# A change to a kernel

A Trainium2 kernel in raw Bass. Each change is traced through the code before it is run; then its result is given, and at the end why.

## The inputs

From the reference program:

~~~python
kernel_name = 'mk_gnn_preln_d2_gnn_r32_f59db1'
~~~

The reference program's inputs, by name, type and shape:

~~~text
x: float32 [3125, 48]
src: int32 [103125]
dst: int32 [103125]
edge_attr_48: float32 [103125, 48]
L0_gnn_eps: float32 [1]
L1_gnn_theta_w: float32 [48, 48]
L1_gnn_theta_b: float32 [48]
L1_gnn_phi_w: float32 [48, 48]
L1_gnn_phi_b: float32 [48]
~~~

## The kernel

This version passes the check below. Parts that the changes do not touch are left out, as marked.

~~~python
from contextlib import ExitStack
import concourse.bass as bass
from concourse import mybir
P = 128
ALU = mybir.AluOpType
ACT = mybir.ActivationFunctionType
F32 = mybir.dt.float32
F16 = mybir.dt.float16
BF16 = mybir.dt.bfloat16
I32 = mybir.dt.int32
AX_X = mybir.AxisListType.X
BIG = 3.0e38
LN_EPS = 1e-5
def gnn_two_layer_kernel(nc, x, src, src_cols, dst, edge_attr, eps, theta_t, theta_b, phi_t, phi_b, out):
    N, D = x.shape
    E = src.shape[0]
    COLS = -(-E // P)
    LAST = E - (P - 1) * COLS
    T = 31
    CHUNKS = COLS // T
    PAIRS = CHUNKS // 2
    A = -(-N // P)
    NT = N - (A - 1) * P
    FULL = (LAST // T) // 2
    assert COLS == CHUNKS * T and CHUNKS == 2 * PAIRS and FULL == PAIRS - 1 and 0 < LAST < COLS
    PB = 8
    TBL = 4
    Q = ((12, 12), (12, 12))
    G = tuple(tuple(T - q for q in pair) for pair in Q)
    QMAX = max(q for pair in Q for q in pair)
    SPLITS = 3
    H = -(-A // 2)
    BANK = 4
    BANKS = 3
    def odd_rows(q):
        return q // (q & -q)
    assert all(odd_rows(q) > 1 for pair in Q for q in pair) and QMAX <= BANK * BANKS and H * P <= 2048
    GROUPS = [(0, 5), (5, 9), (9, H)]
    NG = len(GROUPS)
    HALF = COLS // 2
    A2 = 2 * H
    assert A <= CHUNKS <= A2
    WHOLE = A // PB * PB
    NODES = [(a, a + PB) for a in range(0, WHOLE - PB, PB)]
    NODES += [(a, min(a + TBL, A)) for a in range(WHOLE - PB, A, TBL)]
    table_d = [nc.dram_tensor(f"table{L}_d", (A * P, D), F32) for L in range(2)]
    key_d = nc.dram_tensor("key_d", (COLS * P,), F16)
    scan_d = [nc.dram_tensor(f"scan{L}_d", (P * COLS, D), F32) for L in range(2)]
    with ExitStack() as ctx:
        def sb(name, shape, dt=F32):
            return ctx.enter_context(nc.sbuf_tensor(name, shape, dt))
        def psum(name, shape):
            return ctx.enter_context(nc.psum_tensor(name, shape, F32))
        def sem(name):
            return ctx.enter_context(nc.semaphore(name))
        dst_i = sb("dst_i", [P, COLS], I32)
        src_i = sb("src_i", [P, COLS], I32)
        same = sb("same", [P, COLS])
        penalty = sb("penalty", [P, COLS])
        dst_lo = sb("dst_lo", [P, COLS], BF16)
        dst_hi = sb("dst_hi", [P, COLS], BF16)
        mask = sb("mask", [P, COLS, 2], BF16)
        idx = [sb(f"idx{s}", [P, T], I32) for s in range(2)]
        gat = [sb(f"gat{s}", [P, G[0][s], D]) for s in range(2)]
        attr = [sb(f"attr{s}", [P, T, D]) for s in range(2)]
        msg = sb("msg", [P, D, T + 1])
        keep = sb("keep", [P, D, T + 1])
        state = [sb(f"state{s}", [P, D, T + 1]) for s in range(2)]
# ... lines 69 to 72 left out
        parts = sb("parts", [P, H, SPLITS, 2 * D], BF16)
        picked = sb("picked", [P, QMAX, 2, D])
        xin = sb("xin", [P, A, D])
        cen = sb("cen", [P, 2 * H, D])
        hid = sb("hid", [P, 2 * H, D])
        val = sb("val", [P, A, D])
        atab = sb("atab", [P, 2 * H, D])
        nstat = sb("nstat", [P, 4, A])
        hT = [sb(f"hT{g}", [65, PB * P]) for g in range(2)]
        wcat = sb("wcat", [65, 2 * D])
        eps_t = sb("eps_t", [P, 1])
        rowsel = sb("rowsel", [P, A2 * P], BF16)
        fixsel = sb("fixsel", [P, A2 * P])
        iota_f = sb("iota_f", [P, P])
        pidx = sb("pidx", [P, 1])
        ident = sb("ident", [P, P])
        shift = sb("shift", [P, P])
        wrap = sb("wrap", [P, P])
        pidx_b = sb("pidx_b", [P, 1], BF16)
        negj = sb("negj", [P, 1])
        node = sb("node", [P, A2])
        signs = sb("signs", [P, 2, A2])
        signed = sb("signed", [P, HALF], BF16)
        rowno = sb("rowno", [P, A2])
        last = sb("last", [P, 1])
        cum = sb("cum", [P, A])
        scratch = sb("scratch", [P, A])
# ... lines 100 to 104 left out
        through = [sb(f"through{L}", [P, D]) for L in range(2)]
# ... lines 106 to 110 left out
        fixpen = sb("fixpen", [P, A])
        banks = psum("banks", [P, 8, 512])
        ps_gat = [banks[:, BANKS * s:BANKS * (s + 1), :] for s in range(2)]
        ps_row, ps_small = banks[:, 6, :], banks[:, 7, :]
        ps_fix, ps_hT, ps_tab = banks[:, 0:4, :], banks[:, 4:6, :], banks[:, 6:8, :]
        edges_in = sem("edges_in")
        x_in = sem("x_in")
        cols_in = sem("cols_in")
        key_out = sem("key_out")
        key_in = [[sem(f"key_in{L}{s}") for s in range(2)] for L in range(2)]
        small_in = sem("small_in")
        w_in = sem("w_in")
        attr_in = [sem(f"attr_in{s}") for s in range(2)]
        table_out = [sem(f"table_out{L}") for L in range(2)]
        gathered = [[sem(f"gathered{L}{s}") for s in range(2)] for L in range(2)]
        stored = [[sem(f"stored{L}{s}") for s in range(2)] for L in range(2)]
        ends_in = [[sem(f"ends_in{L}{g}") for g in range(len(NODES))] for L in range(2)]
        out_done = sem("out_done")
        pads_set = sem("pads_set")
# ... lines 130 to 133 left out
        consts_ready = sem("consts_ready")
        var_ready = sem("var_ready")
        std_ready = sem("std_ready")
        table_ready = [sem(f"table_ready{L}") for L in range(2)]
        idx_ready = [sem(f"idx_ready{L}") for L in range(2)]
        summed = [sem(f"summed{L}") for L in range(2)]
        keys_made = sem("keys_made")
        key_ready = [sem(f"key_ready{L}") for L in range(2)]
        onehot_ready = [sem(f"onehot_ready{L}") for L in range(2)]
        groups_done = [sem(f"groups_done{L}") for L in range(2)]
        psum_read = [sem(f"psum_read{L}") for L in range(2)]
        half_summed = sem("half_summed")
        part_cast = [sem(f"part_cast{L}") for L in range(2)]
        rest_ready = [sem(f"rest_ready{L}") for L in range(2)]
        rowsel_ready = sem("rowsel_ready")
        row_mm = sem("row_mm")
        row_read = sem("row_read")
        cum_ready = sem("cum_ready")
        msg_ready = [sem(f"msg_ready{L}") for L in range(2)]
# ... lines 153 to 163 left out
        hid_ready = sem("hid_ready")
        hT_mm = sem("hT_mm")
        hT_copied = sem("hT_copied")
        tab_mm = sem("tab_mm")
        tab_copied = sem("tab_copied")
        out_ready = sem("out_ready")
        chunk_begun = sem("chunk_begun")
        dve_step = sem("dve_step")
        block = ctx.enter_context(nc.Block())
        dst_rows = dst[0:(P - 1) * COLS].rearrange("(p t) -> p t", p=P - 1)
        attr_head = edge_attr[0:(P - 1) * COLS, :].rearrange("(p t) f -> p (t f)", p=P - 1)
        attr_full = bass.AP(edge_attr.tensor, 0, [[COLS * D, P], [1, LAST * D]])
        def full_cols(v):
            return bass.AP(v.tensor, 0, [[COLS, P], [1, LAST]])
        def scan_rows(L):
            return scan_d[L].ap().rearrange("(p t) f -> p (t f)", p=P)
        def node_rows(v):
            return v[0:(A - 1) * P, :].rearrange("(a b) f -> b a f", b=P)
        def key_view(L, s):
            rows_ = odd_rows(Q[L][s])
            w = Q[L][s] * P // rows_
            return keyb[s][:, 0:rows_ * (w + 2)].rearrange("p (r c) -> p r c", c=w + 2)[:, :, 0:w]
        def pair_view(tile, a, b):
            return tile[:, a:b + b % 2, :].rearrange("p (h z) f -> p h (z f)", z=2)
        @block.sync
        def _(sp):
            sp.dma_start(xin[:, 0:A - 1, :], node_rows(x)).then_inc(x_in, 16)
            sp.wait_ge(pads_set, 1)
            sp.dma_start(xin[0:NT, A - 1, :], x[(A - 1) * P:N, :]).then_inc(x_in, 16)
            sp.dma_start(rows[0][:].rearrange("p t f -> p (t f)").bitcast(I32)[:, 0:COLS],
                         src_cols.rearrange("c p -> (c p)").rearrange("(q c) -> q c", q=P)).then_inc(cols_in, 16)
            for tile, v in ((src_i, src), (dst_i, dst)):
                head = v[0:(P - 1) * COLS].rearrange("(p t) -> p t", p=P - 1)
                sp.dma_start(tile[:, 0:LAST], full_cols(v)).then_inc(edges_in, 16)
                sp.dma_start(tile[0:P - 1, LAST:COLS], head[:, LAST:COLS]).then_inc(edges_in, 16)
                if tile is src_i:
                    sp.wait_ge(keys_made, 1)
                    sp.dma_start(key_d.ap().rearrange("(q c) -> q c", q=P),
                                 rows[1][:].rearrange("p t f -> p (t f)").bitcast(F16)[:, 0:COLS]).then_inc(key_out, 16)
            def load_key(L, k, s):
                n = Q[L][s] * P
                sp.dma_start(keyraw[s][:, 0:n], key_d.ap()[bass.ds((k * T + G[L][s]) * P, n)].unsqueeze(0).to_broadcast([P, n])
                             ).then_inc(key_in[L][s], 16)
# ... lines 207 to 225 left out
            def store_chunk(L, i, s):
                sp.wait_ge(unpacked[L], 2 * i + s + 1)
                sp.dma_start(scan_rows(L)[:, bass.ds((2 * i + s) * T * D, T * D)],
                             rows[s][:].rearrange("p t f -> p (t f)")).then_inc(stored[L][s], 16)
            def store_table(L, tile, a, b, n):
                sp.wait_ge(table_ready[L], n)
                sp.dma_start(table_d[L].ap().rearrange("(a b) f -> b a f", b=P)[:, a:b, :], tile[:, a:b, :]).then_inc(table_out[L], 16)
            def next_key(L, i, s):
                sp.wait_ge(key_ready[L], 2 * i + s + 1)
                load_key(L, 2 * i + s + 2, s)
            store_table(0, hid, 0, A, 1)
            with sp.Fori(0, FULL - 1) as i:
                for s in range(2):
                    next_key(0, i, s)
                    sp.wait_ge(msg_ready[0], 2 * i + s + 1)
                    sp.dma_start(attr[s][:].rearrange("p t f -> p (t f)"),
                                 attr_full[:, bass.ds((2 * (i + 1) + s) * T * D, T * D)]).then_inc(attr_in[s], 16)
# ... lines 243 to 266 left out
            for g, (a, b) in enumerate(NODES):
                sp.wait_ge(out_ready, g + 1)
                if a < A - 1:
                    e = min(b, A - 1)
                    sp.dma_start(node_rows(out)[:, a:e, :], val[:, a:e, :]).then_inc(out_done, 16)
                if b == A:
                    sp.dma_start(out[(A - 1) * P:N, :], val[0:NT, A - 1, :]).then_inc(out_done, 16)
            sp.wait_ge(out_done, 16 * (sum(a < A - 1 for a, _ in NODES) + 1))
        @block.gpsimd
        def _(pool):
            nc.gpsimd.iota(pidx[:], [[0, 1]], base=0, channel_multiplier=1, allow_small_or_imprecise_dtypes=True)
            nc.gpsimd.iota(iota_f[:], [[1, P]], base=0, channel_multiplier=0, allow_small_or_imprecise_dtypes=True)
            nc.gpsimd.iota(node[:], [[P, A2]], base=0, channel_multiplier=1, allow_small_or_imprecise_dtypes=True
                           ).then_inc(iota_done, 1)
            nc.gpsimd.iota(fixsel[:], [[1, A2 * P]], base=0, channel_multiplier=0, allow_small_or_imprecise_dtypes=True
                           ).then_inc(numbers_done, 1)
            def gather_chunk(L, i, s):
                pool.wait_ge(idx_ready[L], 2 * i + s + 1)
                pool.sem_inc(chunk_begun, 1)
                to = gat[s] if L == 0 else attr[s]
                for t in range(G[L][s]):
                    nc.gpsimd.indirect_dma_start(
                        out=to[:, t, :], out_offset=None, in_=table_d[L].ap(),
                        in_offset=bass.IndirectOffsetOnAxis(ap=idx[s][:, t:t + 1], axis=0),
                    ).then_inc(gathered[L][s], 16)
            for L in range(2):
                pool.wait_ge(table_out[L], 16 * (1 if L == 0 else len(NODES)))
                with pool.Fori(0, PAIRS) as i:
                    for s in range(2):
                        gather_chunk(L, i, s)
                for s in range(2):
                    pool.wait_ge(stored[L][s], 16 * PAIRS)
                pool.wait_ge(end_ready, 1)
                if L == 1:
                    pool.wait_ge(hid_ready, len(NODES))
                for g, (a0, a1) in enumerate(NODES):
                    for a in range(a0, a1):
                        nc.gpsimd.indirect_dma_start(
                            out=val[:, a, :], out_offset=None, in_=scan_d[L].ap(),
                            in_offset=bass.IndirectOffsetOnAxis(ap=end_i[:, a:a + 1], axis=0),
                        ).then_inc(ends_in[L][g], 16)
        @block.scalar
        def _(act):
            def load_idx(L, i, s):
                nc.scalar.copy(idx[s][:, 0:G[L][s]], src_i[:, bass.ds((2 * i + s) * T, G[L][s])]).then_inc(idx_ready[L], 1)
            def rebase_key(L, i, s):
                act.wait_ge(key_in[L][s], 16 * (i + 1))
                nc.scalar.activation(key_view(L, s), keyraw[s][:, 0:Q[L][s] * P].rearrange("p (r c) -> p r c", r=odd_rows(Q[L][s])),
                                     ACT.Identity, bias=negj[:]).then_inc(key_ready[L], 1)
            def root(n, a, b):
                act.wait_ge(var_ready, n)
                nc.scalar.activation(nstat[:, 3, a:b], nstat[:, 2, a:b], ACT.Sqrt).then_inc(std_ready, 1)
            def cast_part(L, g, n, tile, a, b):
                if n:
                    act.wait_ge(rest_ready[L], (SPLITS - 1) * g + n)
                nc.scalar.copy(parts[:, a // 2:-(-b // 2), n, :], pair_view(tile if n == 0 else atab, a, b)).then_inc(part_cast[L], 1)
            def count_row(k, half):
                act.wait_ge(row_mm, 2 * k + half + 1)
                if half == 0:
                    nc.scalar.copy(rowno[:, bass.ds(k, 1)], ps_row[:, HALF:HALF + 1])
                act.wait_ge(row_read, 2 * k + half + 1)
                nc.scalar.activation(signed[:], ps_row[:, 0:HALF], ACT.Sign, bias=node[:, bass.ds(k, 1)], scale=-1.0,
                                     accum_out=signs[:, half, bass.ds(k, 1)]).then_inc(row_read, 1)
            act.sem_inc(row_read, 1)
            act.wait_ge(edges_in, 64)
            for s in range(2):
                load_idx(0, 0, s)
            root(1, 0, A)
            act.wait_ge(consts_ready, 1)
            rebase_key(0, 0, 0)
            act.wait_ge(table_ready[0], 1)
            for n in range(SPLITS):
                cast_part(0, 0, n, hid, 0, A)
            rebase_key(0, 0, 1)
            def rows_free(L, i):
                for s in range(2):
                    act.wait_ge(stored[L][s], 16 * (i + 1))
            def chunk(L, i, s, more):
                k = 2 * i + s
                nc.scalar.activation(keep[:, :, 1:T + 1], same[:, bass.ds(k * T, T)].unsqueeze(1).to_broadcast([P, D, T]), ACT.Copy,
                                     scale=(1.0, BIG)[L], bias=(0.0, -BIG)[L])
                if L == 0:
                    count_row(k, 0)
                act.wait_ge(summed[L], k + 1)
                if L == 1:
                    act.wait_ge(gathered[L][s], 16 * G[L][s] * (i + 1))
                if L == 0 and more:
                    load_idx(L, i + 1, s)
                nc.scalar.activation(msg[:, :, 1:T + 1].rearrange("p f t -> p t f"), attr[s][:],
                                     ACT.Relu if L == 0 else ACT.Copy).then_inc(msg_ready[L], 1)
                if L == 0:
                    count_row(k, 1)
                if more:
                    if L == 1:
                        act.wait_ge(msg_ready[L], k + 1)
                        load_idx(L, i + 1, s)
                    rebase_key(L, i + 1, s)
                act.wait_ge(scanned[L], k + 1)
                nc.scalar.copy(rows[s][:], state[s][:, :, 1:T + 1].rearrange("p f t -> p t f")).then_inc(unpacked[L], 1)
            def chunks(L):
                with act.Fori(0, PAIRS - 1) as i:
                    for s in range(2):
                        chunk(L, i, s, True)
                    rows_free(L, i)
                for s in range(2):
                    chunk(L, PAIRS - 1, s, False)
            act.wait_ge(flags_ready, 1)
            act.wait_ge(key_out, 16)
            chunks(0)
            for s in range(2):
                load_idx(1, 0, s)
                rebase_key(1, 0, s)
            def cast_rests(g):
                for n in range(1, SPLITS):
                    cast_part(1, g, n, cen, *NODES[g])
            root(2, *NODES[0])
            for g, (a, b) in enumerate(NODES):
                if g:
                    cast_rests(g - 1)
                act.wait_ge(hT_mm, g + 1)
                nc.scalar.copy(hT[g % 2][0:D, 0:(b - a) * P].rearrange("f (k e) -> f k e", k=-(-(b - a) // TBL)),
                               ps_hT[0:D, 0:-(-(b - a) // TBL), 0:min(b - a, TBL) * P]).then_inc(hT_copied, 1)
                if g + 1 < len(NODES):
                    root(g + 3, *NODES[g + 1])
                act.wait_ge(tab_mm, g + 1)
                for z, tile in enumerate((cen, hid)):
                    n = min(b - a, TBL)
                    last_copy = nc.scalar.copy(
                        tile[:, a:b, :].rearrange("p (k a) f -> p k a f", a=n),
                        ps_tab[:, 0:(b - a) // n, 0:n * 2 * D].rearrange("p k (a c f) -> p k a c f", a=n, c=2)[:, :, :, z, :])
                last_copy.then_inc(table_ready[1], 1)
                act.wait_ge(table_ready[1], g + 1)
                cast_part(1, g, 0, cen, a, b)
            cast_rests(len(NODES) - 1)
            rows_free(0, PAIRS - 1)
            act.wait_ge(keep_set, 2)
            chunks(1)
        @block.vector
        def _(dve):
            steps = [0]
            def step(ins):
                steps[0] += 1
                ins.then_inc(dve_step, 1)
                dve.wait_ge(dve_step, steps[0])
            def over_features(v, n=A):
                return v.unsqueeze(2).to_broadcast([P, n, D])
            def layernorm_relu(n, a, b):
                x_, c, h = xin[:, a:b, :], cen[:, a:b, :], hid[:, a:b, :]
                total, mean, var, std = (nstat[:, j, a:b] for j in range(4))
                step(nc.vector.tensor_reduce(total, x_, AX_X, ALU.add))
                step(nc.vector.tensor_scalar(mean, total, 1.0 / D, None, ALU.mult))
                step(nc.vector.tensor_tensor(c, x_, over_features(mean, b - a), ALU.subtract))
                step(nc.vector.tensor_tensor(h, c, c, ALU.mult))
                step(nc.vector.tensor_reduce(total, h, AX_X, ALU.add))
                nc.vector.tensor_scalar(var, total, 1.0 / D, LN_EPS, ALU.mult, ALU.add).then_inc(var_ready, 1)
                dve.wait_ge(std_ready, n)
                step(nc.vector.reciprocal(mean, std))
                return nc.vector.scalar_tensor_tensor(h, c, 0.0, over_features(mean, b - a), ALU.max, ALU.mult)
            def take_rest(L, g, n, tile, a, b):
                dve.wait_ge(part_cast[L], SPLITS * g + n + 1)
                v = pair_view(tile if n == 0 else atab, a, b)
                nc.vector.tensor_tensor(pair_view(atab, a, b), v, parts[:, a // 2:-(-b // 2), n, :], ALU.subtract).then_inc(rest_ready[L], 1)
            nc.vector.memset(src_i[:, LAST:COLS], 0)
            nc.vector.memset(dst_i[:, LAST:COLS], N)
            nc.vector.memset(wcat[:], 0.0)
            nc.vector.memset(edge_i[:], -1)
            nc.vector.memset(xin[:, A - 1, :], 0.0).then_inc(pads_set, 1)
            nc.vector.memset(hid[:, A:A2, :], 0.0)
            dve.wait_ge(iota_done, 1)
            nc.vector.tensor_scalar(negj[:], pidx[:], -1.0, None, ALU.mult)
            nc.vector.tensor_copy(pidx_b[:], pidx[:])
            nc.vector.tensor_scalar(node[:], node[:], 0.5, None, ALU.add).then_inc(consts_ready, 1)
            dve.wait_ge(cols_in, 16)
            cols_i = rows[0][:].rearrange("p t f -> p (t f)").bitcast(I32)[:, 0:COLS]
            low_i, high_i = (v[:].rearrange("p f t -> p (f t)").bitcast(I32)[:, 0:COLS] for v in state)
            keys = rows[1][:].rearrange("p t f -> p (t f)").bitcast(F16)[:, 0:COLS]
            nc.vector.tensor_scalar(low_i, cols_i, P - 1, None, ALU.bitwise_and)
            step(nc.vector.tensor_scalar(high_i, cols_i, 8, 7, ALU.logical_shift_right, ALU.logical_shift_left))
            nc.vector.tensor_tensor(keys, high_i, low_i, ALU.add).then_inc(keys_made, 1)
            dve.wait_ge(x_in, 32)
            layernorm_relu(1, 0, A).then_inc(table_ready[0], 1)
            def onehot_of(L, s, h):
                return nc.vector.tensor_scalar(onehot[:, h, 0:Q[L][s] * P], key_view(L, s), float(h * P), None, ALU.is_equal)
            def onehots(L, k, s):
                dve.wait_ge(key_ready[L], k + 1)
                for j, (a, b) in enumerate(GROUPS):
                    dve.wait_ge(groups_done[L], NG * k + j + 1)
                    for h in range(a, b):
                        last_one = onehot_of(L, s, h)
                    last_one.then_inc(onehot_ready[L], 1)
            dve.sem_inc(psum_read[0], 2)
            dve.sem_inc(psum_read[1], 2)
            dve.wait_ge(key_ready[0], 1)
            for j, (a, b) in enumerate(GROUPS):
                for h in range(a, b):
                    last_one = onehot_of(0, 0, h)
                    if h < SPLITS - 1:
                        take_rest(0, 0, h, hid, 0, A)
                last_one.then_inc(onehot_ready[0], 1)
            dve.wait_ge(small_in, 16 * 7)
            dve.wait_ge(edges_in, 64)
            dve.wait_ge(numbers_done, 1)
            nc.vector.tensor_copy(last[:], dst_i[:, COLS - 1:COLS])
            step(nc.vector.tensor_copy(edge[:], edge_i[:]))
            step(nc.vector.tensor_scalar(rowsel[:], fixsel[:], edge[:, 1:2], None, ALU.is_ge))
            nc.vector.tensor_scalar(low_i, dst_i[:], P - 1, None, ALU.bitwise_and)
            step(nc.vector.tensor_scalar(high_i, dst_i[:], 7, 7, ALU.logical_shift_right, ALU.logical_shift_left))
            nc.vector.tensor_copy(dst_lo[:], low_i)
            nc.vector.tensor_copy(dst_hi[:], high_i)
            step(nc.vector.scalar_tensor_tensor(rowsel[:], fixsel[:], last[:], rowsel[:], ALU.is_lt, ALU.mult))
            nc.vector.memset(same[:, 0:1], 0.0).then_inc(rowsel_ready, 1)
            nc.vector.tensor_tensor(same[:, 1:COLS], dst_i[:, 1:COLS], dst_i[:, 0:COLS - 1], ALU.is_equal).then_inc(flags_ready, 1)
            step(nc.vector.tensor_scalar(low_i, src_i[:], P, 7, ALU.bitwise_and, ALU.logical_shift_right))
            nc.vector.tensor_copy(mask[:, :, 1], low_i)
            nc.vector.tensor_scalar(mask[:, :, 0], low_i, -1.0, 1.0, ALU.mult, ALU.add)
            nc.vector.memset(state[1][:, :, T], 0.0)
            step(nc.vector.memset(keep[:, :, 0], 0.0))
            def constants():
                for h in hT:
                    step(nc.vector.memset(h[:], 0.0))
                    nc.vector.memset(h[64:65, :], 1.0)
                nc.vector.memset(carryT[:, 0:1], 0.0)
                nc.vector.memset(carry[:, D:D + 1], 1.0)
                nc.vector.tensor_scalar(ident[:], iota_f[:], pidx[:], None, ALU.is_equal)
                nc.vector.tensor_scalar(shift[:], iota_f[:], -1.0, pidx[:], ALU.add, ALU.is_equal)
                step(nc.vector.tensor_scalar(wrap[:], iota_f[:], float(P - 1), pidx[:], ALU.add, ALU.is_equal))
                step(nc.vector.tensor_scalar(eps_t[:], eps_t[:], 1.0, None, ALU.add))
                step(nc.vector.scalar_tensor_tensor(xin[:], hid[:, 0:A, :], eps_t[:], xin[:], ALU.mult, ALU.add))
                dve.wait_ge(w_in, 64)
                nc.vector.tensor_tensor(wcat[0:D, 0:D], wcat[0:D, 0:D], wcat[0:D, D:2 * D], ALU.subtract)
# ... lines 497 to 509 left out
            def scan_chunk(L, i, s):
                k = 2 * i + s
                dve.wait_ge(msg_ready[L], k + 1)
                nc.vector.tensor_copy(msg[:, :, 0], state[1 - s][:, :, T]).then_inc(carried[L], 1)
                dve.wait_ge(carried[L], k + 1)
                ops = (ALU.mult, ALU.add) if L == 0 else (ALU.add, ALU.max)
                flat = [v[:].rearrange("p f t -> p (f t)") for v in (state[s], keep, msg)]
                nc.vector.tensor_tensor_scan(flat[0], flat[1], flat[2], 0.0, *ops).then_inc(scanned[L], 1)
                dve.wait_ge(scanned[L], k + 1)
# ... lines 519 to 534 left out
            def sum_chunk(L, i, s, attr_dmas):
                k = 2 * i + s
                own, q = attr[s][:, G[L][s]:T, :], Q[L][s]
                if L == 0:
                    pick(L, i, s)
                    dve.wait_ge(attr_in[s], 16 * (i + attr_dmas))
                    nc.vector.tensor_tensor(own, own, picked[:, 0:q, 0, :], ALU.add).then_inc(half_summed, 1)
                    dve.wait_ge(half_summed, k + 1)
                    nc.vector.tensor_tensor(own, own, picked[:, 0:q, 1, :], ALU.add)
                    dve.wait_ge(gathered[0][s], 16 * G[L][s] * (i + 1))
                    theirs = attr[s][:, 0:G[L][s], :]
                    nc.vector.tensor_tensor(theirs, theirs, gat[s][:], ALU.add).then_inc(summed[L], 1)
                else:
                    pick(L, i, s)
                    nc.vector.tensor_tensor(own, picked[:, 0:q, 0, :], picked[:, 0:q, 1, :], ALU.add).then_inc(summed[L], 1)
            def layer(L):
                with dve.Fori(0, PAIRS - 1) as i:
                    for s in range(2):
                        onehots(L, 2 * i + s + 1, 1 - s)
                        sum_chunk(L, i, s, 1)
                        scan_chunk(L, i, s)
                i = PAIRS - 1
                for s in range(2):
                    if s == 0:
                        onehots(L, 2 * i + 1, 1)
                    if L == 0:
                        (constants, cut_segments)[s]()
                    sum_chunk(L, i, s, 2 if 0 < LAST - (2 * FULL + s) * T < T else 1)
                    scan_chunk(L, i, s)
# ... lines 564 to 567 left out
            step(nc.vector.tensor_scalar(scratch[:], rowno[:, 0:A], float(COLS), None, ALU.mult))
            nc.vector.tensor_tensor(cum[:], cum[:], scratch[:], ALU.add).then_inc(cum_ready, 1)
            dve.wait_ge(cum_ready, 1)
            step(nc.vector.tensor_scalar(scratch[:], cum[:], -1.0, 0.0, ALU.add, ALU.max))
# ... lines 572 to 575 left out
            def stitch(L):
                nc.vector.tensor_copy(trail[:], state[1][:, :, T]).then_inc(trail_ready, 1)
                dve.wait_ge(trail_mm, L + 1)
                nc.vector.tensor_copy(trailT[:], ps_small[0:D, 0:P])
                step(nc.vector.tensor_copy(throughT[L][:], ps_small[0:D, P:2 * P]))
                ops = (ALU.mult, ALU.add) if L == 0 else (ALU.add, ALU.max)
                nc.vector.tensor_tensor_scan(carryT[:, 1:P + 1], throughT[L][:], trailT[:], 0.0, *ops).then_inc(carryT_ready, 1)
                dve.wait_ge(carry_mm, L + 1)
                nc.vector.tensor_copy(carry[:, 0:D], ps_small[:, 0:D]).then_inc(carry_ready, 1)
            def fix(a, b):
                n = b - a
                o = a % PB * (D + 1)
                return ps_fix[:, a // PB, o:o + n * (D + 1)].rearrange("p (a f) -> p a f", a=n)
            def take_rests(g):
                for n in range(SPLITS - 1):
                    take_rest(1, g, n, cen, *NODES[g])
# ... lines 592 to 595 left out
            for a in range(0, A, PB):
                b = min(a + PB, A)
                step(nc.vector.tensor_tensor(xin[:, a:b, :], xin[:, a:b, :], fix(a, b)[:, :, 0:D], ALU.add))
            for g, (a, b) in enumerate(NODES):
                dve.wait_ge(ends_in[0][g], 16 * (b - a))
                v = val[:, a:b, :]
                step(nc.vector.tensor_tensor(v, v, over_features(has[:, a:b], b - a), ALU.mult))
                step(nc.vector.tensor_tensor(xin[:, a:b, :], xin[:, a:b, :], v, ALU.add))
                layernorm_relu(g + 2, a, b).then_inc(hid_ready, 1)
                if g:
                    take_rests(g - 1)
            take_rests(len(NODES) - 1)
            nc.vector.memset(keep[:, :, 0], -BIG)
            nc.vector.memset(state[1][:, :, T], 0.0).then_inc(keep_set, 2)
            layer(1)
            stitch(1)
            dve.wait_ge(fix_mm, 2)
            for g, (a, b) in enumerate(NODES):
                n = b - a
                c, f, ps = cen[:, a:b, :], fixpen[:, a:b], fix(a, b)
                step(nc.vector.tensor_scalar(f, ps[:, :, D], BIG, -BIG, ALU.mult, ALU.add))
                step(nc.vector.tensor_tensor(c, ps[:, :, 0:D], f.unsqueeze(2).to_broadcast([P, n, D]), ALU.add))
            for g, (a, b) in enumerate(NODES):
# ... lines 619 to 622 left out
                step(nc.vector.tensor_tensor(v, v, over_features(has[:, a:b], b - a), ALU.mult))
                nc.vector.tensor_tensor(v, v, xin[:, a:b, :], ALU.add).then_inc(out_ready, 1)
        @block.tensor
        def _(pe):
            def find_row(k, half):
                pe.wait_ge(rowsel_ready, 1)
                pe.wait_ge(row_read, 2 * k + half + 1)
                sel, cols = rowsel[:, bass.ds(k * P, P)], slice(half * HALF, (half + 1) * HALF)
                if half == 0:
                    nc.tensor.matmul(ps_row[:, HALF:HALF + 1], sel, pidx_b[:], start=True, stop=True)
                nc.tensor.matmul(ps_row[:, 0:HALF], sel, dst_lo[:, cols], start=True, stop=False)
                nc.tensor.matmul(ps_row[:, 0:HALF], sel, dst_hi[:, cols], start=False, stop=True).then_inc(row_mm, 1)
            for L in range(2):
                pe.sem_inc(groups_done[L], NG)
            def gather_chunk(L, i, s):
                k = 2 * i + s
                for j, (a, b) in enumerate(GROUPS):
                    pe.wait_ge(onehot_ready[L], NG * k + j + 1)
                    if j == 0:
                        pe.wait_ge(psum_read[L], k + 1)
                    for h in range(a, b):
                        w = D * min(A - 2 * h, 2)
                        for q in range(Q[L][s]):
                            for n in range(SPLITS):
                                o = q % BANK * 2 * D
                                last_one = nc.tensor.matmul(
                                    ps_gat[s][:, q // BANK, o:o + w], onehot[:, h, q * P:(q + 1) * P], parts[:, h, n, 0:w],
                                    start=(h == 0 and q % BANK == 0 and n == 0),
                                    stop=(h == H - 1 and n == SPLITS - 1 and (q % BANK == BANK - 1 or q == Q[L][s] - 1)))
                    last_one.then_inc(groups_done[L], 1)
                    if L == 0 and j:
                        find_row(k, j - 1)
            def layer(L):
                pe.wait_ge(part_cast[L], SPLITS * (1 if L == 0 else len(NODES)))
                with pe.Fori(0, PAIRS) as i:
                    for s in range(2):
                        gather_chunk(L, i, s)
            def stitch(L):
                pe.wait_ge(trail_ready, L + 1)
                nc.tensor.transpose(ps_small[0:D, 0:P], trail[:], ident[:])
                nc.tensor.transpose(ps_small[0:D, P:2 * P], through[L][:], ident[:]).then_inc(trail_mm, 1)
                pe.wait_ge(carryT_ready, L + 1)
                nc.tensor.transpose(ps_small[:, 0:D], carryT[:, 0:P], ident[0:D, 0:D]).then_inc(carry_mm, 1)
                pe.wait_ge(carry_ready, L + 1)
                for a in range(A):
                    o = (a % PB) * (D + 1)
                    last_one = nc.tensor.matmul(ps_fix[:, a // PB, o:o + D + 1], fixsel[:, a * P:(a + 1) * P], carry[:],
                                                start=True, stop=True)
                last_one.then_inc(fix_mm, 1)
            layer(0)
            pe.wait_ge(cum_ready, 1)
            nc.tensor.matmul(ps_row[:, 0:A], shift[:], cum[:], start=True, stop=False)
            nc.tensor.matmul(ps_row[:, 1:A], wrap[:], cum[:, 0:A - 1], start=False, stop=True).then_inc(cum_mm, 1)
            stitch(0)
            for g, (a, b) in enumerate(NODES):
                pe.wait_ge(hid_ready, g + 1)
                if g:
                    pe.wait_ge(hT_copied, g)
                for n in range(b - a):
                    last_one = nc.tensor.transpose(ps_hT[0:D, n // TBL, n % TBL * P:(n % TBL + 1) * P], hid[:, a + n, :], ident[:])
                last_one.then_inc(hT_mm, 1)
                pe.wait_ge(hT_copied, g + 1)
                if g:
                    pe.wait_ge(table_ready[1], g)
                for n in range(b - a):
                    o = n % TBL * 2 * D
# ... lines 689 to 693 left out
def kernel(x, src, dst, edge_attr_48, L0_gnn_eps, L1_gnn_theta_w, L1_gnn_theta_b, L1_gnn_phi_w, L1_gnn_phi_b):
# ... lines 695 to 708 left out
    for name, a in ins.items():
        a = _np.ascontiguousarray(a)
        arrays[f"in_{name}_dram"] = a
        args.append(nc.dram_tensor(f"in_{name}_dram", a.shape, _mybir.dt.from_np(a.dtype), kind="ExternalInput").ap())
    out = nc.dram_tensor("out_dram", tuple(_np.shape(x)), F32, kind="ExternalOutput").ap()
# ... lines 714 to 717 left out
~~~

## The check

Each version is built for the chip and then run in the instruction-level simulator with its race detector on. The run must end, and the outputs must be finite and agree with the reference within bounds. A version can fail by a data race, a semaphore race, a deadlock, NaN or inf, wrong values, a read of memory that it has not written, or a refusal by the build. The simulator fills memory that was never written with NaN and refuses most reads of bytes that still belong to an earlier tile.

## Change 1, to the kernel above

~~~diff
--- before.py
+++ after.py
@@ -37,9 +37,12 @@
     assert all(odd_rows(q) > 1 for pair in Q for q in pair) and QMAX <= BANK * BANKS and H * P <= 2048
     GROUPS = [(0, 5), (5, 9), (9, H)]
     NG = len(GROUPS)
+    CENTRE = N // 2
+    assert N - CENTRE <= 2048
     HALF = COLS // 2
     A2 = 2 * H
     assert A <= CHUNKS <= A2
+    FIRST = [(0, H - H % 2), (H - H % 2, A)]
     WHOLE = A // PB * PB
     NODES = [(a, a + PB) for a in range(0, WHOLE - PB, PB)]
     NODES += [(a, min(a + TBL, A)) for a in range(WHOLE - PB, A, TBL)]
@@ -56,9 +59,7 @@
         dst_i = sb("dst_i", [P, COLS], I32)
         src_i = sb("src_i", [P, COLS], I32)
         same = sb("same", [P, COLS])
-        penalty = sb("penalty", [P, COLS])
-        dst_lo = sb("dst_lo", [P, COLS], BF16)
-        dst_hi = sb("dst_hi", [P, COLS], BF16)
+        dst_c = sb("dst_c", [P, COLS], F16)
         mask = sb("mask", [P, COLS, 2], BF16)
         idx = [sb(f"idx{s}", [P, T], I32) for s in range(2)]
         gat = [sb(f"gat{s}", [P, G[0][s], D]) for s in range(2)]
@@ -81,14 +82,14 @@
         hT = [sb(f"hT{g}", [65, PB * P]) for g in range(2)]
         wcat = sb("wcat", [65, 2 * D])
         eps_t = sb("eps_t", [P, 1])
-        rowsel = sb("rowsel", [P, A2 * P], BF16)
+        rowsel = sb("rowsel", [P, A2 * P], F16)
         fixsel = sb("fixsel", [P, A2 * P])
         iota_f = sb("iota_f", [P, P])
         pidx = sb("pidx", [P, 1])
         ident = sb("ident", [P, P])
         shift = sb("shift", [P, P])
         wrap = sb("wrap", [P, P])
-        pidx_b = sb("pidx_b", [P, 1], BF16)
+        pidx_h = sb("pidx_h", [P, 1], F16)
         negj = sb("negj", [P, 1])
         node = sb("node", [P, A2])
         signs = sb("signs", [P, 2, A2])
@@ -114,7 +115,7 @@
         ps_row, ps_small = banks[:, 6, :], banks[:, 7, :]
         ps_fix, ps_hT, ps_tab = banks[:, 0:4, :], banks[:, 4:6, :], banks[:, 6:8, :]
         edges_in = sem("edges_in")
-        x_in = sem("x_in")
+        x_in = [sem(f"x_in{g}") for g in range(2)]
         cols_in = sem("cols_in")
         key_out = sem("key_out")
         key_in = [[sem(f"key_in{L}{s}") for s in range(2)] for L in range(2)]
@@ -143,7 +144,7 @@
         groups_done = [sem(f"groups_done{L}") for L in range(2)]
         psum_read = [sem(f"psum_read{L}") for L in range(2)]
         half_summed = sem("half_summed")
-        part_cast = [sem(f"part_cast{L}") for L in range(2)]
+        part_cast = [[sem(f"part{n}_cast{L}") for n in range(SPLITS)] for L in range(2)]
         rest_ready = [sem(f"rest_ready{L}") for L in range(2)]
         rowsel_ready = sem("rowsel_ready")
         row_mm = sem("row_mm")
@@ -169,6 +170,8 @@
         out_ready = sem("out_ready")
         chunk_begun = sem("chunk_begun")
         dve_step = sem("dve_step")
+        blocks_ready = sem("blocks_ready")
+        masks_ready = sem("masks_ready")
         block = ctx.enter_context(nc.Block())
         dst_rows = dst[0:(P - 1) * COLS].rearrange("(p t) -> p t", p=P - 1)
         attr_head = edge_attr[0:(P - 1) * COLS, :].rearrange("(p t) f -> p (t f)", p=P - 1)
@@ -185,13 +188,16 @@
             return keyb[s][:, 0:rows_ * (w + 2)].rearrange("p (r c) -> p r c", c=w + 2)[:, :, 0:w]
         def pair_view(tile, a, b):
             return tile[:, a:b + b % 2, :].rearrange("p (h z) f -> p h (z f)", z=2)
+        block_i = msg[:].rearrange("p f t -> p (f t)").bitcast(I32)[:, 0:COLS]
         @block.sync
         def _(sp):
-            sp.dma_start(xin[:, 0:A - 1, :], node_rows(x)).then_inc(x_in, 16)
-            sp.wait_ge(pads_set, 1)
-            sp.dma_start(xin[0:NT, A - 1, :], x[(A - 1) * P:N, :]).then_inc(x_in, 16)
             sp.dma_start(rows[0][:].rearrange("p t f -> p (t f)").bitcast(I32)[:, 0:COLS],
                          src_cols.rearrange("c p -> (c p)").rearrange("(q c) -> q c", q=P)).then_inc(cols_in, 16)
+            cut = FIRST[0][1]
+            sp.dma_start(xin[:, 0:cut, :], node_rows(x)[:, 0:cut, :]).then_inc(x_in[0], 16)
+            sp.dma_start(xin[:, cut:A - 1, :], node_rows(x)[:, cut:A - 1, :]).then_inc(x_in[1], 16)
+            sp.wait_ge(pads_set, 1)
+            sp.dma_start(xin[0:NT, A - 1, :], x[(A - 1) * P:N, :]).then_inc(x_in[1], 16)
             for tile, v in ((src_i, src), (dst_i, dst)):
                 head = v[0:(P - 1) * COLS].rearrange("(p t) -> p t", p=P - 1)
                 sp.dma_start(tile[:, 0:LAST], full_cols(v)).then_inc(edges_in, 16)
@@ -233,7 +239,8 @@
             def next_key(L, i, s):
                 sp.wait_ge(key_ready[L], 2 * i + s + 1)
                 load_key(L, 2 * i + s + 2, s)
-            store_table(0, hid, 0, A, 1)
+            for g, (a, b) in enumerate(FIRST):
+                store_table(0, hid, a, b, g + 1)
             with sp.Fori(0, FULL - 1) as i:
                 for s in range(2):
                     next_key(0, i, s)
@@ -280,6 +287,9 @@
                            ).then_inc(iota_done, 1)
             nc.gpsimd.iota(fixsel[:], [[1, A2 * P]], base=0, channel_multiplier=0, allow_small_or_imprecise_dtypes=True
                            ).then_inc(numbers_done, 1)
+            pool.wait_ge(blocks_ready, 1)
+            nc.gpsimd.tensor_copy(mask[:, :, 1], block_i)
+            nc.gpsimd.tensor_scalar(mask[:, :, 0], block_i, -1.0, 1.0, ALU.mult, ALU.add).then_inc(masks_ready, 1)
             def gather_chunk(L, i, s):
                 pool.wait_ge(idx_ready[L], 2 * i + s + 1)
                 pool.sem_inc(chunk_begun, 1)
@@ -290,7 +300,7 @@
                         in_offset=bass.IndirectOffsetOnAxis(ap=idx[s][:, t:t + 1], axis=0),
                     ).then_inc(gathered[L][s], 16)
             for L in range(2):
-                pool.wait_ge(table_out[L], 16 * (1 if L == 0 else len(NODES)))
+                pool.wait_ge(table_out[L], 16 * len((FIRST, NODES)[L]))
                 with pool.Fori(0, PAIRS) as i:
                     for s in range(2):
                         gather_chunk(L, i, s)
@@ -319,7 +329,7 @@
             def cast_part(L, g, n, tile, a, b):
                 if n:
                     act.wait_ge(rest_ready[L], (SPLITS - 1) * g + n)
-                nc.scalar.copy(parts[:, a // 2:-(-b // 2), n, :], pair_view(tile if n == 0 else atab, a, b)).then_inc(part_cast[L], 1)
+                nc.scalar.copy(parts[:, a // 2:-(-b // 2), n, :], pair_view(tile if n == 0 else atab, a, b)).then_inc(part_cast[L][n], 1)
             def count_row(k, half):
                 act.wait_ge(row_mm, 2 * k + half + 1)
                 if half == 0:
@@ -331,10 +341,11 @@
             act.wait_ge(edges_in, 64)
             for s in range(2):
                 load_idx(0, 0, s)
-            root(1, 0, A)
+            for g, (a, b) in enumerate(FIRST):
+                root(g + 1, a, b)
             act.wait_ge(consts_ready, 1)
             rebase_key(0, 0, 0)
-            act.wait_ge(table_ready[0], 1)
+            act.wait_ge(table_ready[0], len(FIRST))
             for n in range(SPLITS):
                 cast_part(0, 0, n, hid, 0, A)
             rebase_key(0, 0, 1)
@@ -379,15 +390,15 @@
             def cast_rests(g):
                 for n in range(1, SPLITS):
                     cast_part(1, g, n, cen, *NODES[g])
-            root(2, *NODES[0])
+            root(3, *NODES[0])
             for g, (a, b) in enumerate(NODES):
-                if g:
-                    cast_rests(g - 1)
+                if g > 1:
+                    cast_rests(g - 2)
                 act.wait_ge(hT_mm, g + 1)
                 nc.scalar.copy(hT[g % 2][0:D, 0:(b - a) * P].rearrange("f (k e) -> f k e", k=-(-(b - a) // TBL)),
                                ps_hT[0:D, 0:-(-(b - a) // TBL), 0:min(b - a, TBL) * P]).then_inc(hT_copied, 1)
                 if g + 1 < len(NODES):
-                    root(g + 3, *NODES[g + 1])
+                    root(g + 4, *NODES[g + 1])
                 act.wait_ge(tab_mm, g + 1)
                 for z, tile in enumerate((cen, hid)):
                     n = min(b - a, TBL)
@@ -397,7 +408,8 @@
                 last_copy.then_inc(table_ready[1], 1)
                 act.wait_ge(table_ready[1], g + 1)
                 cast_part(1, g, 0, cen, a, b)
-            cast_rests(len(NODES) - 1)
+            for g in range(len(NODES) - 2, len(NODES)):
+                cast_rests(g)
             rows_free(0, PAIRS - 1)
             act.wait_ge(keep_set, 2)
             chunks(1)
@@ -423,7 +435,7 @@
                 step(nc.vector.reciprocal(mean, std))
                 return nc.vector.scalar_tensor_tensor(h, c, 0.0, over_features(mean, b - a), ALU.max, ALU.mult)
             def take_rest(L, g, n, tile, a, b):
-                dve.wait_ge(part_cast[L], SPLITS * g + n + 1)
+                dve.wait_ge(part_cast[L][n], g + 1)
                 v = pair_view(tile if n == 0 else atab, a, b)
                 nc.vector.tensor_tensor(pair_view(atab, a, b), v, parts[:, a // 2:-(-b // 2), n, :], ALU.subtract).then_inc(rest_ready[L], 1)
             nc.vector.memset(src_i[:, LAST:COLS], 0)
@@ -434,8 +446,8 @@
             nc.vector.memset(hid[:, A:A2, :], 0.0)
             dve.wait_ge(iota_done, 1)
             nc.vector.tensor_scalar(negj[:], pidx[:], -1.0, None, ALU.mult)
-            nc.vector.tensor_copy(pidx_b[:], pidx[:])
-            nc.vector.tensor_scalar(node[:], node[:], 0.5, None, ALU.add).then_inc(consts_ready, 1)
+            nc.vector.tensor_copy(pidx_h[:], pidx[:])
+            nc.vector.tensor_scalar(node[:], node[:], 0.5 - CENTRE, None, ALU.add).then_inc(consts_ready, 1)
             dve.wait_ge(cols_in, 16)
             cols_i = rows[0][:].rearrange("p t f -> p (t f)").bitcast(I32)[:, 0:COLS]
             low_i, high_i = (v[:].rearrange("p f t -> p (f t)").bitcast(I32)[:, 0:COLS] for v in state)
@@ -443,8 +455,11 @@
             nc.vector.tensor_scalar(low_i, cols_i, P - 1, None, ALU.bitwise_and)
             step(nc.vector.tensor_scalar(high_i, cols_i, 8, 7, ALU.logical_shift_right, ALU.logical_shift_left))
             nc.vector.tensor_tensor(keys, high_i, low_i, ALU.add).then_inc(keys_made, 1)
-            dve.wait_ge(x_in, 32)
-            layernorm_relu(1, 0, A).then_inc(table_ready[0], 1)
+            for g, (a, b) in enumerate(FIRST):
+                dve.wait_ge(x_in[g], 16 * (g + 1))
+                layernorm_relu(g + 1, a, b).then_inc(table_ready[0], 1)
+            dve.wait_ge(edges_in, 64)
+            nc.vector.tensor_scalar(block_i, src_i[:], P, 7, ALU.bitwise_and, ALU.logical_shift_right).then_inc(blocks_ready, 1)
             def onehot_of(L, s, h):
                 return nc.vector.tensor_scalar(onehot[:, h, 0:Q[L][s] * P], key_view(L, s), float(h * P), None, ALU.is_equal)
             def onehots(L, k, s):
@@ -464,23 +479,17 @@
                         take_rest(0, 0, h, hid, 0, A)
                 last_one.then_inc(onehot_ready[0], 1)
             dve.wait_ge(small_in, 16 * 7)
-            dve.wait_ge(edges_in, 64)
             dve.wait_ge(numbers_done, 1)
             nc.vector.tensor_copy(last[:], dst_i[:, COLS - 1:COLS])
             step(nc.vector.tensor_copy(edge[:], edge_i[:]))
             step(nc.vector.tensor_scalar(rowsel[:], fixsel[:], edge[:, 1:2], None, ALU.is_ge))
-            nc.vector.tensor_scalar(low_i, dst_i[:], P - 1, None, ALU.bitwise_and)
-            step(nc.vector.tensor_scalar(high_i, dst_i[:], 7, 7, ALU.logical_shift_right, ALU.logical_shift_left))
-            nc.vector.tensor_copy(dst_lo[:], low_i)
-            nc.vector.tensor_copy(dst_hi[:], high_i)
-            step(nc.vector.scalar_tensor_tensor(rowsel[:], fixsel[:], last[:], rowsel[:], ALU.is_lt, ALU.mult))
-            nc.vector.memset(same[:, 0:1], 0.0).then_inc(rowsel_ready, 1)
+            nc.vector.tensor_scalar(dst_c[:], dst_i[:], float(-CENTRE), None, ALU.add)
+            nc.vector.scalar_tensor_tensor(rowsel[:], fixsel[:], last[:], rowsel[:], ALU.is_lt, ALU.mult).then_inc(rowsel_ready, 1)
+            nc.vector.memset(same[:, 0:1], 0.0)
             nc.vector.tensor_tensor(same[:, 1:COLS], dst_i[:, 1:COLS], dst_i[:, 0:COLS - 1], ALU.is_equal).then_inc(flags_ready, 1)
-            step(nc.vector.tensor_scalar(low_i, src_i[:], P, 7, ALU.bitwise_and, ALU.logical_shift_right))
-            nc.vector.tensor_copy(mask[:, :, 1], low_i)
-            nc.vector.tensor_scalar(mask[:, :, 0], low_i, -1.0, 1.0, ALU.mult, ALU.add)
             nc.vector.memset(state[1][:, :, T], 0.0)
             step(nc.vector.memset(keep[:, :, 0], 0.0))
+            dve.wait_ge(masks_ready, 1)
             def constants():
                 for h in hT:
                     step(nc.vector.memset(h[:], 0.0))
@@ -601,10 +610,11 @@
                 v = val[:, a:b, :]
                 step(nc.vector.tensor_tensor(v, v, over_features(has[:, a:b], b - a), ALU.mult))
                 step(nc.vector.tensor_tensor(xin[:, a:b, :], xin[:, a:b, :], v, ALU.add))
-                layernorm_relu(g + 2, a, b).then_inc(hid_ready, 1)
-                if g:
-                    take_rests(g - 1)
-            take_rests(len(NODES) - 1)
+                layernorm_relu(g + 3, a, b).then_inc(hid_ready, 1)
+                if g > 1:
+                    take_rests(g - 2)
+            for g in range(len(NODES) - 2, len(NODES)):
+                take_rests(g)
             nc.vector.memset(keep[:, :, 0], -BIG)
             nc.vector.memset(state[1][:, :, T], 0.0).then_inc(keep_set, 2)
             layer(1)
@@ -629,9 +639,8 @@
                 pe.wait_ge(row_read, 2 * k + half + 1)
                 sel, cols = rowsel[:, bass.ds(k * P, P)], slice(half * HALF, (half + 1) * HALF)
                 if half == 0:
-                    nc.tensor.matmul(ps_row[:, HALF:HALF + 1], sel, pidx_b[:], start=True, stop=True)
-                nc.tensor.matmul(ps_row[:, 0:HALF], sel, dst_lo[:, cols], start=True, stop=False)
-                nc.tensor.matmul(ps_row[:, 0:HALF], sel, dst_hi[:, cols], start=False, stop=True).then_inc(row_mm, 1)
+                    nc.tensor.matmul(ps_row[:, HALF:HALF + 1], sel, pidx_h[:], start=True, stop=True)
+                nc.tensor.matmul(ps_row[:, 0:HALF], sel, dst_c[:, cols], start=True, stop=True).then_inc(row_mm, 1)
             for L in range(2):
                 pe.sem_inc(groups_done[L], NG)
             def gather_chunk(L, i, s):
@@ -653,7 +662,8 @@
                     if L == 0 and j:
                         find_row(k, j - 1)
             def layer(L):
-                pe.wait_ge(part_cast[L], SPLITS * (1 if L == 0 else len(NODES)))
+                for n in range(SPLITS):
+                    pe.wait_ge(part_cast[L][n], (1, len(NODES))[L])
                 with pe.Fori(0, PAIRS) as i:
                     for s in range(2):
                         gather_chunk(L, i, s)
~~~

### Trace

**Step 1. The hunks.**
- Constants: `CENTRE = N // 2`, an assert, and `FIRST`, two node ranges that meet at the even number `H - H % 2`.
- SBUF: `penalty`, `dst_lo`, `dst_hi` go and F16 `dst_c` comes. `rowsel` becomes F16, and `pidx_b` becomes F16 `pidx_h`.
- Semaphores: `x_in` becomes two, `part_cast` becomes 2 x 3, and `blocks_ready` and `masks_ready` are added. That is 7 more.
- `block_i` is an int32 alias of `msg`.
- SP: the `src_cols` load moves first, x loads in pieces, and layer 0's table is stored in two pieces.
- Pool: two instructions make `mask`, and the `table_out` wait is `16 * len(...)`.
- ACT: two roots at the start, later root numbers up by one, and `cast_rests` lags by two.
- DVE: `node` is shifted by `CENTRE`, the layernorm loops over `FIRST`, `block_i` is made, the dst split becomes one instruction, and `take_rests` lags by two.
- PE: one dst matmul per half, and a wait on three `part_cast` semaphores.

**Step 2. Space and names.** Per partition, `penalty` (4 bytes per column), `dst_lo` and `dst_hi` (2 each) leave, and `dst_c` (2) arrives, so SBUF shrinks. Seven more semaphores join a set of roughly a hundred, against the 256 on the core, of which some are reserved. No printed line still uses `penalty`, `dst_lo`, `dst_hi` or `pidx_b`. The interiors of `cut_segments`, `kernel`, `pick` and part of `sum_chunk` are left out.

**Step 3. FIRST and x.** `GROUPS` ends with `(9, H)`, so H is at least 10, and `H * P <= 2048` caps it at 16. For H = 16 the cut is 16; for H = 11 it is 10. Both are below A - 1. `x_in[0]` gets one DMA, and the wait is 16. `x_in[1]` gets two DMAs, and the wait is 32, the full total, so no partial mix can satisfy it. The tail DMA into `xin[0:NT, A - 1, :]` still follows `pads_set`; the head DMAs do not touch column A - 1. The `src_cols` load into `rows[0]` has no printed earlier writer.

**Step 4. Start-up order: can it deadlock?** DVE makes the keys after `cols_in` and increments `keys_made`; SP needs that before the dst loads. DVE has not yet waited on x or edges there. SP then issues dst, and `edges_in` reaches 64. ACT passes `edges_in`, then `root(1)` and `root(2)`. DVE's first layernorm gives `var_ready` 1 and waits `std_ready` 1, and the second does 2 and 2. `nstat`, `cen` and `hid` slices are disjoint between the two. `table_ready[0]` goes 1, 2; SP stores at 1 and at 2; ACT casts at 2. `table_out[0]` reaches 32 and Pool waits 32. No cycle.

**Step 5. Mask on GpSimd.** DVE waits `edges_in` 64, writes `block_i` and increments `blocks_ready`. Pool waits for it, then runs `tensor_copy(mask[:, :, 1], block_i)` and `tensor_scalar(mask[:, :, 0], ...)` with `masks_ready` on the second only. Does that cover the first? The Trainium skill's GPSIMD page says each core starts the next instruction only after its own share of the previous one, and an instruction completes when all eight cores are done. So the second's completion covers the first. Both operands lie in SBUF, and the second instruction reads nothing that the first wrote.

**Step 6. Is the alias on msg safe?** The next writers of `msg` are ACT's activation, after `act.wait_ge(summed[L], k + 1)`, and DVE's copy into `msg[:, :, 0]`. `summed[0]` first rises in `sum_chunk`, after DVE's `dve.wait_ge(masks_ready, 1)`. Pool's reads therefore precede both. Size: `state` has the same shape `[P, D, T + 1]` and already holds COLS int32 words through the same view. `pick` follows that wait as well.

**Step 7. dst_c values.** dst runs from 0 to N, the pad being N. Less `CENTRE`, that is -N//2 to N - N//2, with magnitude at most 2048 by the assert. F16 holds such integers exactly, `pidx_h` up to 127 too, and `rowsel` is 0 or 1. The assert holds because A <= 32 bounds N by 4096.

**Step 8. Does shifting break nodes with no row?** An unselected node gives `ps_row` = 0, which now means dst = `CENTRE`. `last` of partition 127 is the pad N, so nodes at N or above select no row. Before, Sign saw n + 0.5, positive. Now it sees n + 0.5 - `CENTRE` with n >= N, still positive: the same sum. Nodes below N are selected by exactly one row if `edge[:, 1]` holds the previous row's last dst, as the -1 memset and the range compare suggest; its load is left out. For them -(dst - C) + (n + 0.5 - C) equals n + 0.5 - dst. The printed uses of `node` are only this bias.

**Step 9. DVE waits removed with the dst split.** The new `scalar_tensor_tensor` reads `rowsel`, whose writer was stepped, and `last`, written before an earlier stepped instruction. `dst_c` is written just before it on the strictly FIFO engine, and `rowsel_ready` on the later instruction stands for both. No DVE instruction reads `dst_c`. The memset of `same[:, 0:1]` precedes the instruction that carries `flags_ready`. `state[1][:, :, T]` overlaps the old `high_i`, last read by the key add, with the whole stepped layernorm in between.

**Step 10. PSUM in find_row.** The `pidx_h` matmul writes column HALF, then the dst matmul with `start=True` writes 0:HALF. The Trainium skill's PSUM page says such a start clears bits over the bank, not data, so column HALF keeps its value. Dropping the accumulating second matmul leaves a single closed group. `row_mm` sits on the last matmul; reads by ACT and rewrites remain gated by `row_mm` and `row_read`.

**Step 11. The lag of two.** NODES has at least 3 entries, since A >= 19.
- g = 0: ACT does `root(3)`, the hT copy, `root(4)`, the table copy and cast 0. DVE's layernorm 3 needs `std_ready` 3.
- g = 1: DVE's layernorm 4 needs `root(4)`, issued in ACT's trip 0. No rests on either side.
- g = 2: DVE's layernorm 5 needs `root(5)` from ACT's trip 1. Then `take_rests(0)`: n = 0 waits `part_cast[1][0]` >= 1, given in trip 0. ACT's trip 2 begins `cast_rests(0)`: n = 1 waits `rest_ready` 1, DVE's n = 1 waits `part_cast[1][1]` >= 1, and ACT's n = 2 waits `rest_ready` 2.
- End: both sides do the last two groups in the same order.

Could cast 0 of a later group satisfy a wait for a rest? The semaphores are separate per n, so each counts groups in order. PE waits for `len(NODES)` on all three. DVE's layernorm g uses `cen` of its own group, disjoint from the group whose rests are taken.

**Step 12. Weighing.** No printed line yields a fault. The riskiest new access is Pool's read of `block_i` in `msg`, closed by `dve.wait_ge(masks_ready, 1)` before any `summed[0]`. The centred dst is next, closed by the 2048 assert and the sign for n >= N. What remains is a stale name, or a use of `node` in unseen lines. The forecast is that the version will pass.

Verdict before the run: it passes the check (chance of passing: 89 in 100).

### Result

The version passed the check.

## Why change 1 passed

A near version failed with a data race:

~~~text
RaceCondition: Single-core race (core 0)
READ(atab) without proper synchronization with prior op WRITE(atab) which is DVE instruction #620, but this READ is only synchronized with DVE instructions through #618.
Prior Instruction I-1419 : DVE TensorTensor wait:S[part_cast1]>=1 out=[dt.float32@atab_set:[[1248, 128], [1, 384]]] in=[dt.float32@cen_set:[[1248, 128], [1, 384]], dt.bfloat16@parts_set:[[3744, 128], [288, 4], [1, 96]]] op=AluOpType.subtract  update:S[rest_ready1]++1
[cut]
~~~

From that version to this one:

~~~diff
--- before.py
+++ after.py
@@ -145,5 +145,5 @@
         psum_read = [sem(f"psum_read{L}") for L in range(2)]
         half_summed = sem("half_summed")
-        part_cast = [sem(f"part_cast{L}") for L in range(2)]
+        part_cast = [[sem(f"part{n}_cast{L}") for n in range(SPLITS)] for L in range(2)]
         rest_ready = [sem(f"rest_ready{L}") for L in range(2)]
         rowsel_ready = sem("rowsel_ready")
@@ -330,5 +330,5 @@
                 if n:
                     act.wait_ge(rest_ready[L], (SPLITS - 1) * g + n)
-                nc.scalar.copy(parts[:, a // 2:-(-b // 2), n, :], pair_view(tile if n == 0 else atab, a, b)).then_inc(part_cast[L], 1)
+                nc.scalar.copy(parts[:, a // 2:-(-b // 2), n, :], pair_view(tile if n == 0 else atab, a, b)).then_inc(part_cast[L][n], 1)
             def count_row(k, half):
                 act.wait_ge(row_mm, 2 * k + half + 1)
@@ -436,5 +436,5 @@
                 return nc.vector.scalar_tensor_tensor(h, c, 0.0, over_features(mean, b - a), ALU.max, ALU.mult)
             def take_rest(L, g, n, tile, a, b):
-                dve.wait_ge(part_cast[L], SPLITS * g + n + 1)
+                dve.wait_ge(part_cast[L][n], g + 1)
                 v = pair_view(tile if n == 0 else atab, a, b)
                 nc.vector.tensor_tensor(pair_view(atab, a, b), v, parts[:, a // 2:-(-b // 2), n, :], ALU.subtract).then_inc(rest_ready[L], 1)
@@ -663,5 +663,6 @@
                         find_row(k, j - 1)
             def layer(L):
-                pe.wait_ge(part_cast[L], SPLITS * (1 if L == 0 else len(NODES)))
+                for n in range(SPLITS):
+                    pe.wait_ge(part_cast[L][n], (1, len(NODES))[L])
                 with pe.Fori(0, PAIRS) as i:
                     for s in range(2):
~~~

The risk is the two-group lag. ACT now casts part 0 of group 0, then part 0 of group 1, and only in its third trip runs `cast_rests(0)`; DVE likewise runs `take_rests(0)` at g = 2.

The near version kept one `part_cast[L]` and the wait `SPLITS * g + n + 1`. For group 0 and n = 1 that is 2, which part 0 of group 1 can supply. That cast was never ordered after `rest_ready`, so the wait proves neither that the part-1 cast exists nor that DVE's own write of `atab` finished. The message names that write, #620: `S[part_cast1]>=1`, from `cen` and `parts` into `atab`. The reader is cut off; likely it is DVE's n = 1 subtract, which reads `atab`.

Here `dve.wait_ge(part_cast[L][n], g + 1)` accepts only casts of part n, in group order. For n = 1, ACT first waits for `rest_ready`, which #620 increments, so the wait orders the read behind that write. The rule comes from the code and the message; the Trainium skill's VectorE page adds that the drain alone does not make such a same-engine read safe.

In the kernel before the change, the lag of one protected the shared count: `cast_rests(g - 1)` preceded part 0 of group g, so the casts came in counting order.

On a chip. No chip run of this version is shown, and a pass in the simulator leaves that open.

The trace in hindsight. Step 11 decided it: it asked whether a later group's part 0 could satisfy a rest's wait and closed it with "The semaphores are separate per n". The near version's race confirms that suspicion. Recounted, a shared semaphore gives 2 after part 0 of groups 0 and 1, exactly the wait for group 0's n = 1. One remark in step 2 is false: it counts part of `sum_chunk` among the left-out lines, but its body is printed in full; the verdict does not rest on it. Step 8 rested on the left-out load of `edge`, and step 2 left the interiors of `cut_segments`, `kernel` and `pick` open; for this check the pass settles those doubts. Step 12 ranked the `msg` alias as riskiest, though step 11 holds the sharper risk.

To carry over. When a change delays some increments of a shared counting semaphore behind those of later groups, recount which increment meets each wait, including waits that also order an engine behind its own earlier write.
